# Four-direction selective scan, then attention and spectral-filter convolution, in fp32

A Trainium2 kernel in Tile, and a series of changes to it. Each change is traced through the code, then its result is given.

The generator `layer0` runs the selective scan for four batches: for each `(k, c)` in `ORDER` and each state `n`, `unit` builds `dA` and `s`, scans them on the Vector engine and multiplies by `bC`, and TensorE transposes the products into `y[h]`. The generators in `side`, `ahead` and `later` slip epilogues, a batch's `prologue` and its `gate` between these units. `layer1` follows one batch behind with attention and the spectral filters, and it starts batch `b` only when `done[0] > b`. PSUM holds eight banks: two `as`, four `da`, `y0` and `y1`. Dependencies tracked per tile order the engines, and a tile takes a slot of its tag at its first write, once every access to the tile that held the slot has finished.

## The inputs

The reference program's inputs, by name, type and shape:

~~~text
x: float32 [4, 48, 48, 128]
L0_conv_in_proj_w: float32 [512, 128]
L0_conv_conv_w: float32 [256, 1, 3, 3]
L0_conv_conv_b: float32 [256]
L0_conv_x_proj_w: float32 [4, 40, 256]
L0_conv_dt_proj_w: float32 [4, 256, 8]
L0_conv_dt_proj_b: float32 [4, 256]
L0_conv_A_logs: float32 [1024, 16]
L0_conv_Ds: float32 [1024]
L0_conv_norm_g: float32 [256]
L0_conv_norm_b: float32 [256]
L0_conv_out_proj_w: float32 [128, 256]
L1_ffn_sigma: float32 [16]
L1_ffn_phi: float32 [4096, 16]
L1_ffn_M_u: float32 [4, 3, 128, 128]
L1_ffn_M_phi_plus: float32 [4, 16, 128, 128]
L1_ffn_M_phi_minus: float32 [4, 16, 128, 128]
L1_ffn_log_weights: float32 [4]
L1_ffn_gumbel: float32 [4]
~~~

## The kernel

This version passes the check below. Parts that the changes do not touch are left out, as marked.

~~~python
from collections import deque
from contextlib import ExitStack
import concourse.bass as bass
import concourse.tile as tile
from concourse import mybir
from concourse.masks import make_identity
from concourse._compat import with_exitstack
F32 = mybir.dt.float32
AF = mybir.ActivationFunctionType
ALU = mybir.AluOpType
AX = mybir.AxisListType
PSUM = bass.MemoryType.PSUM
DRAM = bass.MemoryType.DRAM
P = 128
B, H, W, C = 4, 48, 48, 128
L = H * W
NJ = L // 256
NT = L // P
D, NS, R, K = 256, 16, 8, 4
NH = D // P
CH = 384
NC = L // CH
NB = CH // P
RW = CH // W
KF = 16
NF = 4
LA = L // 2
SEGS = [(0, 144, 3), (144, 288, 2), (288, 576, 1), (576, 1152, 0)]
LN_EXP_SET = 6
SHIFT = -64.0
RATE = 0.7
NCB = 5
NEAR = 2 * CH + 1
FAR = 2 * NCB * (P + 1)
TT = FAR + CH + 1
SB = 10
HEAD_PE = {n for n in range(NS) if n % 8 not in (0, 3, 6)}
HEAD_C = {(n, 1) for n in range(NS) if n % 8 != 7}
BODY_C = set()
PAIRS = [set(), set(), {0, 2, 4, 6}, {0, 2, 4, 6}]
FAST = {(3, k) for k in range(0, KF, 2)} | {(2, k) for k in range(10, KF, 2)}
AHEAD = 6
TAPS_PE = 2
ZSTEP = 16
YBACK = 10
AHEAD1 = 60.0
PREP = 2
NBC = 5
LAG = 7
@with_exitstack
def hybrid_kernel(ctx: ExitStack, tc: tile.TileContext, a: dict, out: bass.AP):
    nc = tc.nc
    const = ctx.enter_context(tc.tile_pool(name="const", bufs=1))
    l0 = ctx.enter_context(tc.tile_pool(name="l0", bufs=1))
    st = ctx.enter_context(tc.tile_pool(name="st", bufs=1))
    dram = ctx.enter_context(tc.tile_pool(name="dram", bufs=1, space=DRAM))
    psum = ctx.enter_context(tc.tile_pool(name="psum", bufs=1, space=PSUM))
    nc.scalar.add_instruction(mybir.InstLoadActFuncSet(
        name=nc.get_next_instruction_name(), act_func_set_id=LN_EXP_SET))
    def bank(name):
        return psum.tile([P, 512], F32, tag="as", name=name, bufs=2)
    def scratch(name):
        return psum.tile([P, 512], F32, tag="da", name=name, bufs=4)
    ident = const.tile([P, P], F32, name="ident")
    make_identity(nc, ident)
    mhalf = const.tile([P, NT], F32, name="mhalf")
    nc.vector.memset(mhalf, -0.5)
    shift = const.tile([P, 1], F32, name="shift")
    nc.vector.memset(shift, SHIFT)
    def transpose(dst, src, start=True, stop=True):
        n = src.shape[0]
        nc.tensor.matmul(dst, src, ident[:n, :n], is_transpose=True, start=start, stop=stop)
    def load(name, shape, src):
        t = const.tile(shape, F32, name=name)
        nc.sync.dma_start(t, src)
        return t
    win = load("win", [P, 2 * D], a["in_proj_wT"])
    cw = load("cw", [P, NH, 9], a["conv_w"].rearrange("(h p) t -> p h t", p=P))
# ... lines 79 to 81 left out
    A = load("A", [P, K, NH, NS], a["A_logs"].rearrange("(k h p) n -> p k h n", p=P, h=NH))
# ... lines 83 to 88 left out
    dsum = const.tile([P, NH], F32, name="dsum")
# ... lines 90 to 92 left out
    skip = const.tile([P, NH, P], F32, name="skip")
    for h in range(NH):
        nc.vector.tensor_scalar_mul(skip[:, h], ident, dsum[:, h:h + 1])
    ones = const.tile([P, 1], F32, name="ones")
    nc.vector.tensor_add(ones, ident[:, R:R + 1], ident[:, 64 + R:65 + R])
    gmean = const.tile([P, C // 4, 4], F32, name="gmean")
# ... lines 99 to 104 left out
    carry = const.tile([P, NH, NS], F32, name="carry")
    xpad = [const.tile([P, RW + 2, W + 2], F32, name=f"xpad{i}") for i in range(2)]
    for t in xpad:
        nc.vector.memset(t, 0.0)
    t_d = [dram.tile([L, C], F32, name=f"t{b}") for b in range(B)]
    comb_d = dram.tile([KF * 2, 3 * NCB, 2 * P], F32, name="comb_d")
    y_d = [dram.tile([L, D], F32, name=f"y{i}_d") for i in range(3)]
    G_d = dram.tile([KF, P, 2, NF, C], F32, name="G_d")
    Gu_d = dram.tile([P, 3, NF, C], F32, name="Gu_d")
    def in_order(t, k, c):
        v = t if k % 2 == 0 else t.rearrange("p h w -> p w h")
        return v[:, c * RW:(c + 1) * RW, :]
    def as3(t):
        return t.rearrange("p (r w) -> p r w", w=W)
    begun, firsts, xd_d, done, norms = {}, {}, {}, [0], {}
    later = deque()
    spare = [st.tile([P, NJ, 2, C], F32, tag="xn", bufs=2, name=f"spare{q}").rearrange("p J f c -> p (J f c)")
# ... lines 122 to 125 left out
    dAs = [st.tile([P, NJ, 2, C], F32, tag="t", name="dAs0").rearrange("p J f c -> p (J f c)"),
           st.tile([P, L + 2], F32, tag="xnT", name="dAs1"), st.tile([P, L], F32, tag="acc", name="dAs2")]
    dAs = [x[:, i * CH:(i + 1) * CH] for x in dAs for i in range(NC)]
    def take(ring):
        ring.append(ring.pop(0))
        return ring[-1]
    def on_pool(b, n, h):
        return (n, h) in (HEAD_C if b == 0 else BODY_C)
    def in_pairs(b, n):
        return n // 2 in PAIRS[b]
    def sigmoid(e, v):
        nc.scalar.activation(e, v, AF.Exp, scale=-1.0)
        nc.scalar.activation(e, e, AF.Ln, bias=1.0)
        nc.scalar.activation(e, e, AF.Exp, scale=-1.0)
    def x_columns(b, lo, hi, space, name):
        n = (hi - lo) * W
        J = 3 if n == CH else 4
        xt = l0.tile([P, 4, C], F32, tag="xt", bufs=2, name=f"x{name}{b}_{lo}")[:n // J, :J]
        nc.sync.dma_start(xt, a["x"][b, lo * W:hi * W].rearrange("(j p) c -> p j c", p=n // J))
        ps = space(f"xtr{name}{b}_{lo}")
        for j in range(J):
            transpose(ps[:, j * n // J:(j + 1) * n // J], xt[:, j])
        return ps[:, :n]
    def x_normed(b, g, *rows):
        ps = x_columns(b, *rows)
        x = l0.tile([P, (RW + 2) * W], F32, tag="xn", bufs=2, name=f"xn{rows[-1]}{b}_{rows[0]}")[:, :ps.shape[1]]
        nc.scalar.activation(x, ps, AF.Identity, scale=g[:, 3:4], bias=g[:, 4:5])
        return x
    def prologue(b):
        zs_d = dram.tile([P, NH, L], F32, tag="zs", bufs=2, name=f"zs{b}")
        xc = [l0.tile([P, H, W], F32, tag=f"xc{h}", name=f"xc{b}_{h}") for h in range(NH)]
        begun[b] = xc, zs_d
        firsts[b] = {}
        xd_d[b] = [dram.tile([P, L], F32, tag=f"xd{q}", bufs=2, name=f"xd{b}_{q}") for q in range(2)]
        stats = l0.tile([P, NC, 6], F32, tag="gst", name=f"gst{b}")
# ... lines 161 to 163 left out
        mv = l0.tile([P, 2], F32, tag="gmv", name=f"gmv{b}")
        nc.vector.bn_aggr(mv, stats)
        g = l0.tile([P, 5], F32, tag="gg", name=f"gg{b}")
# ... lines 167 to 178 left out
        if b == 0:
            dg = st.tile([P, TT], F32, tag="tt", bufs=4, name="dg")[:, :9 * P].rearrange("p (t c) -> p t c", t=9)
            for t in range(9):
                nc.scalar.mul(dg[:, t], ident, cw[:, 0, t:t + 1])
        for c in range(NC):
            for h in range(NH):
# ... lines 185 to 197 left out
                v = l0.tile([P, CH], F32, tag="w", bufs=3, name=f"v{b}_{h}_{c}")
# ... lines 199 to 209 left out
                e = l0.tile([P, CH], F32, tag="e", bufs=2, name=f"se{b}_{h}_{c}")
                sigmoid(e, v)
                nc.gpsimd.tensor_tensor(xc[h][:, c * RW:(c + 1) * RW, :], as3(e), as3(v), ALU.mult)
                yield
                if h == 0 and c > 1 or b > 0 and h == 0 and c == 1:
                    x_proj(b, 0, c - 1)
            if b == 0 and c == 0:
                x_proj(b, 0, 0)
                for _ in prep(b, 0, 0, firsts[b]):
                    pass
            if b > 0 and c == 2:
                preparing = prep(b, 0, 0, firsts[b])
            if b > 0 and c >= 2:
                next(preparing, None)
        x_proj(b, 0, NC - 1)
        later.append(gate(b, g, zs_d))
    def gate(b, g, zs_d):
        for c in range(NC):
            x = x_normed(b, g, c * RW, (c + 1) * RW, scratch, "z")
            for h in range(NH):
                ps = scratch(f"z{b}_{h}_{c}")
                nc.tensor.matmul(ps[:, :CH], win[:, D + h * P:D + (h + 1) * P], x, start=True, stop=True)
                v = l0.tile([P, CH], F32, tag="w", bufs=3, name=f"zv{b}_{h}_{c}")
                nc.scalar.copy(v, ps[:, :CH])
                e = l0.tile([P, CH], F32, tag="e", bufs=2, name=f"ze{b}_{h}_{c}")
# ... lines 235 to 238 left out
    def x_proj(b, q, c):
        cs = slice(c * CH, (c + 1) * CH)
        ps = scratch(f"xp{b}_{q}_{c}")
        for h in range(NH):
            nc.tensor.matmul(ps[:, :CH], xw[:, h, q, :], in_order(begun[b][0][h], q, c),
                             start=(h == 0), stop=(h == NH - 1))
        xd = l0.tile([P, CH], F32, tag="yt", bufs=3, name=f"xd{b}_{q}_{c}")
        nc.scalar.activation(xd, ps[:, :CH], AF.Identity, bias=ones)
        nc.sync.dma_start(xd_d[b][q][:, cs], xd)
        if b == 0:
            ps = scratch(f"bt{b}_{q}_{c}")
            for j in range(NB):
                transpose(ps[:, j * P:(j + 1) * P], xd[:, j * P:(j + 1) * P])
            nc.scalar.copy(bT[q][:, c], ps[:, :CH].rearrange("p (j r x) -> p j r x", j=NB, r=2)[:, :, :, 32:32 + NS])
    def prep(b, k, c, res):
        q, r0 = k % 2, 64 * (k // 2)
        cs = slice(c * CH, (c + 1) * CH)
        xr = l0.tile([P, CH], F32, tag="xr", bufs=2, name=f"xr{b}_{k}_{c}")[r0:r0 + R + 1]
        nc.sync.dma_start(xr, xd_d[b][q][r0:r0 + R + 1, cs])
        yield
        for h in range(NH):
            ps = scratch(f"dt{b}_{k}_{c}_{h}")
            nc.tensor.matmul(ps[:, :CH], dtw[r0:r0 + R + 1, q, h * P:(h + 1) * P], xr, start=True, stop=True)
            e = l0.tile([P, CH], F32, tag="e", bufs=2, name=f"e{b}_{k}_{c}_{h}")
            nc.scalar.activation(e, ps[:, :CH], AF.Abs)
            r = l0.tile([P, CH], F32, tag="w", bufs=3, name=f"r{b}_{k}_{c}_{h}")
            nc.scalar.activation(r, ps[:, :CH], AF.Relu)
            nc.scalar.activation(e, e, AF.Exp, scale=-1.0)
            u = l0.tile([P, CH], F32, tag="u", bufs=2, name=f"u{b}_{k}_{c}_{h}")
            nc.vector.tensor_scalar_add(u, e, 1.0)
            w = l0.tile([P, CH], F32, tag="w", bufs=3, name=f"w{b}_{k}_{c}_{h}")
            nc.vector.scalar_tensor_tensor(w, u, 1.0, e, ALU.subtract, ALU.subtract)
            nc.vector.tensor_tensor(w, r, w, ALU.subtract)
            dt = l0.tile([P, CH], F32, tag=f"dt{h}", bufs=2, name=f"dt{b}_{k}_{c}_{h}")
            nc.scalar.activation(dt, u, AF.Ln)
            nc.gpsimd.tensor_tensor(dt, dt, w, ALU.add)
            du = l0.tile([P, CH], F32, tag=f"du{h}", bufs=2, name=f"du{b}_{k}_{c}_{h}")
            nc.gpsimd.tensor_tensor(as3(du), as3(dt), in_order(begun[b][0][h], k, c), ALU.mult)
            res[h] = dt, du, take(duTs) if b == 0 else None
            yield
        if b == 0:
            yield
            for h in range(NH):
                ps = scratch(f"dut{b}_{k}_{c}_{h}")
                for j in range(NB):
                    transpose(ps[:, j * P:(j + 1) * P], res[h][1][:, j * P:(j + 1) * P])
                nc.scalar.copy(res[h][2], ps[:, :CH])
                yield
    def y_rows(i, c, h):
        return y_d[i].rearrange("(j p) (h d) -> p h j d", p=P, h=NH)[:, h, c * NB:(c + 1) * NB]
    def y_back(b, i, c):
        yr = [l0.tile([P, CH], F32, tag="yr", bufs=4, name=f"yr{b}_{i}_{c}_{h}") for h in range(NH)]
        for h in range(NH):
            nc.sync.dma_start(yr[h].rearrange("p (j d) -> p j d", j=NB), y_rows(i, c, h))
        return yr
    def epilogue(b, c, y, others, zs_d):
        cs = slice(c * CH, (c + 1) * CH)
        rows = slice(c * NB, (c + 1) * NB)
        xt = l0.tile([P, NB, C], F32, tag="xe", name=f"xr{b}_{c}")
        nc.sync.dma_start(xt, a["x"][b].rearrange("(j p) c -> p j c", p=P)[:, rows])
        pl = []
        for h in range(NH):
            yl = l0.tile([P, CH], F32, tag="yt", bufs=3, name=f"yl{b}_{c}_{h}")
            nc.vector.tensor_tensor(yl, y[h][:, :CH], others[0][h], ALU.add)
            nc.gpsimd.tensor_tensor(yl, yl, others[1][h], ALU.add)
            pl.append(yl)
        yield
        mv = l0.tile([P, NB, 2], F32, tag="emv", bufs=2, name=f"emv{b}_{c}")
        for j in range(NB):
            stats = l0.tile([P, NH, 6], F32, tag="est", bufs=2, name=f"est{b}_{c}_{j}")
            for h in range(NH):
                nc.vector.bn_stats(stats[:, h], pl[h][:, j * P:(j + 1) * P])
            nc.vector.bn_aggr(mv[:, j], stats)
        rs = l0.tile([P, NB], F32, tag="ers", bufs=2, name=f"ers{b}_{c}")
        nc.vector.tensor_scalar_add(rs, mv[:, :, 1], 1e-5)
        nc.gpsimd.tensor_tensor(rs, rs, mhalf[:, :NB], ALU.pow)
        yield
        zs = [l0.tile([P, CH], F32, tag="e", bufs=2, name=f"zr{b}_{c}_{h}") for h in range(NH)]
        yg = []
        for h in range(NH):
            nc.sync.dma_start(zs[h], zs_d[:, h, cs])
            for j in range(NB):
                js = slice(j * P, (j + 1) * P)
                nc.vector.tensor_scalar(pl[h][:, js], pl[h][:, js], mv[:, j, 0:1], rs[:, j:j + 1],
                                        ALU.subtract, ALU.mult)
            ps = scratch(f"eb{b}_{c}_{h}")
            for j in range(NB):
                transpose(ps[:, j * P:(j + 1) * P], pl[h][:, j * P:(j + 1) * P])
            g = l0.tile([P, CH], F32, tag="u", bufs=2, name=f"yg{b}_{c}_{h}")
            nc.scalar.activation(g, ps[:, :CH], AF.Identity, scale=ng[:, h:h + 1], bias=nb[:, h:h + 1])
            nc.gpsimd.tensor_tensor(g, g, zs[h], ALU.mult)
            yg.append(g)
            yield
        ps = scratch(f"eo{b}_{c}")
        for j in range(NB):
            for h in range(NH):
                nc.tensor.matmul(ps[:, j * C:(j + 1) * C], yg[h][:, j * P:(j + 1) * P], ow[:, h, :],
                                 start=(h == 0), stop=(h == NH - 1))
        xf = xt.rearrange("p j c -> p (j c)")
        nc.vector.tensor_tensor(xf, xf, ps[:, :NB * C], ALU.add)
        nc.sync.dma_start(t_d[b].rearrange("(j p) c -> p j c", p=P)[:, rows], xt)
        yield
    ORDER = [(k, c) for k in (0, 1, 3, 2) for c in (range(NC) if k < 2 else reversed(range(NC)))]
    def unit(b, k, c, n, h, dt, du, duT, bB, bC, dB):
        name = f"{b}_{k}_{c}_{n}_{h}"
        rev = k >= 2
        first, last = (NC - 1, 0) if rev else (0, NC - 1)
        pool_c = on_pool(b, n, h)
        if dB is not None:
            dA = take(dAs)
            s = psum.tile([P, 512], F32, tag="as" if h == 0 else "da", bufs=2 if h == 0 else 4, name=f"s{name}")[:, :CH]
            for j in range(NB):
                js = slice(j * P, (j + 1) * P)
                nc.tensor.matmul(s[:, js], duT[:, js], dB[:, j], start=True, stop=True)
        else:
            dA = psum.tile([P, 512], F32, tag="da", bufs=4, name=f"h{name}")[:, :CH]
            s = l0.tile([P, CH], F32, tag="s", bufs=SB, name=f"s{name}")
            nc.gpsimd.tensor_tensor(s, du, bB, ALU.mult)
        nc.scalar.activation(dA, dt, AF.Exp, scale=A[:, k, h, n:n + 1])
        in_sbuf, in_psum = (dA, s) if dB is not None else (s, dA)
        hs = in_sbuf if pool_c else in_psum
        init = 0.0 if c == first else carry[:, h, n:n + 1]
        way = slice(None, None, -1 if rev else 1)
        nc.vector.tensor_tensor_scan(hs[:, way], dA[:, way], s[:, way], init, ALU.mult, ALU.add)
        end = 0 if rev else CH - 1
        if pool_c:
            if c != last:
                nc.vector.tensor_copy(carry[:, h, n:n + 1], hs[:, end:end + 1])
            nc.gpsimd.tensor_tensor(hs, hs, bC, ALU.mult)
        else:
            nc.vector.tensor_tensor(in_sbuf, hs, bC, ALU.mult)
            if c != last:
                nc.scalar.copy(carry[:, h, n:n + 1], hs[:, end:end + 1])
        return in_sbuf
    def layer0():
        side, ahead = deque(), deque()
        def step(queue):
            while queue:
                try:
                    next(queue[0])
                    return
                except StopIteration:
                    queue.popleft()
        def finish(queue):
            while queue:
                step(queue)
        waiting, ends, side_y = [], [], [None] * NH
        def add_up(keep):
            while len(waiting) > keep:
                s, y, h, start, stop, more = waiting.pop(0)
                for j in range(NB):
                    transpose(y[:, j * P:(j + 1) * P], s[:, j * P:(j + 1) * P], start and j == 0,
                              stop and j == NB - 1)
                if start and more is not None:
                    for j in range(NB):
                        nc.tensor.matmul(y[:, j * P:(j + 1) * P], more[:, j * P:(j + 1) * P], skip[:, h],
                                         start=False, stop=False)
                if stop:
                    ends.pop(0)(h)
        def end_of(b, k, c, y, others):
            def end(h):
                if k == ORDER[-1][0]:
                    side_y[h] = y[h]
                    if h == NH - 1:
                        side.append(epilogue(b, c, list(side_y), others, begun[b][1]))
                    return
                yt = l0.tile([P, CH], F32, tag="yt", bufs=3, name=f"yt{b}_{k}_{c}_{h}")
                if k < 2:
                    nc.scalar.copy(yt, y[h][:, :CH])
                    nc.sync.dma_start(y_rows(k, c, h), yt.rearrange("p (j d) -> p j d", j=NB))
                    return
                nc.vector.tensor_tensor(yt, y[h][:, :CH], others[0][h], ALU.add)
                by_column = y_d[2].rearrange("(r w) (h d) -> w r h d", w=W, h=NH)
                for i in range(RW):
                    for j in range(NB):
                        lo, hi = max(i * H, j * P), min((i + 1) * H, (j + 1) * P)
                        if lo < hi:
                            nc.sync.dma_start(by_column[c * RW + i, lo - i * H:hi - i * H, h],
                                              yt[lo - j * P:hi - j * P, j * P:(j + 1) * P])
            return end
        start0 = prologue(0)
        for _ in range(NC + 1 + AHEAD * NH):
            next(start0)
        ahead.append(start0)
        for b in range(B):
            xc = begun[b][0]
            ready = None
            for i, (k, c) in enumerate(ORDER):
                now, ready, preparing = firsts[b] if i == 0 else ready, {}, None
                q, rev = k % 2, k // 2
                y = [psum.tile([P, 512], F32, tag=f"y{h}", name=f"y{b}_{k}_{c}_{h}") for h in range(NH)]
# ... lines 430 to 432 left out
                for n in range(NS):
                    if n == YBACK and k >= 2:
                        others.extend(y_back(b, x, c) for x in ((1,) if k == 3 else (0, 2)))
                    if i + 1 < len(ORDER):
                        if n == 0 and ORDER[i + 1] == (1, 0):
                            for j in range(NC):
                                x_proj(b, 1, j)
                        if n == PREP:
                            preparing = prep(b, *ORDER[i + 1], ready)
                        if n >= PREP and n % 2 == 0:
                            next(preparing, None)
                        if n == NS // 2 and i + 2 == len(ORDER) and 0 < b < B - 1:
                            ahead.append(prologue(b + 1))
                    src = xd_d[b][q].rearrange("(r s n) l -> r s n l", r=2, s=4)[rev, 2:, n, c * CH:(c + 1) * CH]
                    bB = dB = None
                    if b == 0 and n in HEAD_PE:
                        dB = st.tile([P, NB, P], F32, tag="U", bufs=5, name=f"dB{b}_{k}_{c}_{n}")
                        for j in range(NB):
                            nc.scalar.mul(dB[:, j], ident, bT[q][:, c, j, rev, n:n + 1])
                    else:
                        bB = l0.tile([P, CH], F32, tag="bB", bufs=3, name=f"bB{b}_{k}_{c}_{n}")
                        nc.sync.dma_start(bB, src[0].partition_broadcast(P))
                    bC = l0.tile([P, CH], F32, tag="bC", bufs=NBC, name=f"bC{b}_{k}_{c}_{n}")
                    nc.sync.dma_start(bC, src[1].partition_broadcast(P))
                    for h in range(NH):
                        s = unit(b, k, c, n, h, *now[h], bB, bC, dB)
                        pair = in_pairs(b, n)
                        if pair and n % 2 == 0:
                            held[h] = s
                            continue
                        if pair:
                            nc.gpsimd.tensor_tensor(held[h], held[h], s, ALU.add)
                            s = held[h]
                        more = None
                        if k == ORDER[0][0]:
                            more = xc[h].rearrange("p h w -> p (h w)")[:, c * CH:(c + 1) * CH]
                        waiting.append((s, y[h], h, n == 0 or (pair and n == 1), n == NS - 1, more))
                        add_up(LAG)
                    step(side)
                    step(ahead)
                    if n % 2 or b == 0:
                        step(ahead)
                    if n % ZSTEP == ZSTEP - 1:
                        step(later)
                    yield 1.0 / (NS * len(ORDER))
            add_up(0)
            finish(side)
            finish(ahead)
            done[0] = b + 1
            if b == 0:
                for _ in prologue(1):
                    yield 0.002
    def weights():
        sm = lambda n, w: st.tile([P, w], F32, tag=f"w_{n}", name=n)
# ... lines 487 to 508 left out
        ws = st.tile([P, KF, NF], F32, tag="w_ws", name="ws")
        for i in range(NF):
            nc.vector.tensor_scalar_mul(ws[:, :, i], sg, wts[:, i:i + 1])
        ph = st.tile([P, TT], F32, tag="tt", bufs=4, name="ph")[:2 * KF, :LA]
        nc.sync.dma_start(ph, a["phi"].rearrange("k q l -> (k q) l")[:, :LA])
        lag = lambda m: ph[:, LA - P * (m + 1):LA - P * (m - 1)]
        both = st.tile([P, TT], F32, tag="tt", bufs=4, name="both")[:2 * KF, :6 * 2 * P].rearrange(
# ... lines 516 to 522 left out
        for i in range(3):
            comb = st.tile([P, TT], F32, tag="tt", bufs=4, name=f"comb{i}")[:2 * KF, :NCB * 2 * P].rearrange(
                "p (j c) -> p j c", j=NCB)
            if i < 2:
                d = [lag(3 * i + 1 + x) for x in range(5)]
            else:
                d = [lag(1), lag(2), both[:, 0], both[:, 1], both[:, 2]]
            nc.vector.tensor_tensor(v, d[1], d[3], ALU.subtract)
# ... lines 531 to 541 left out
        def mix(dst, src, w):
            nc.vector.tensor_scalar_mul(dst[:, 0], src[:, 0], w[:, 0:1])
            for i in range(1, NF):
                nc.vector.scalar_tensor_tensor(dst[:, i], src[:, i], w[:, i:i + 1], dst[:, i - 1],
                                               ALU.mult, ALU.add)
        for k in range(KF):
            mp, ms = (st.tile([P, TT], F32, tag="tt", bufs=4, name=f"{x}{k}")[:, :2 * NF * C].rearrange(
# ... lines 549 to 553 left out
            G = st.tile([P, 2, NF, C], F32, tag="G", bufs=2, name=f"Gw{k}")
# ... lines 555 to 558 left out
        for j in range(3):
            mu = st.tile([P, TT], F32, tag="tt", bufs=4, name=f"mu{j}")[:, :NF * C].rearrange("p (i e) -> p i e", i=NF)
            nc.sync.dma_start(mu, a["M_u"][:, j].rearrange("i d e -> d i e"))
            G = st.tile([P, 2, NF, C], F32, tag="G", bufs=2, name=f"Gu{j}")
# ... lines 563 to 565 left out
    GJ = 3
    GT = 2 * GJ
    def norm_tokens(name, src, dst, g):
        s3, d3 = (t.rearrange("p J f c -> p (J f) c")[:, g * GT:(g + 1) * GT] for t in (src, dst))
        stats = st.tile([P, GT, 6], F32, tag="ln_st", bufs=2, name=f"{name}_st{g}")
        mv = st.tile([P, GT, 2], F32, tag="ln_mv", bufs=2, name=f"{name}_mv{g}")
        rs = st.tile([P, GT], F32, tag="ln_rs", bufs=2, name=f"{name}_rs{g}")
        for i in range(GT):
            nc.vector.bn_stats(stats[:, i], s3[:, i])
            nc.vector.bn_aggr(mv[:, i], stats[:, i])
        nc.vector.tensor_scalar_add(rs, mv[:, :, 1], 1e-5)
        nc.gpsimd.tensor_tensor(rs, rs, mhalf[:, :GT], ALU.pow)
        for i in range(GT):
            nc.vector.tensor_scalar(d3[:, i], s3[:, i], mv[:, i, 0:1], rs[:, i:i + 1], ALU.subtract, ALU.mult)
    def begin1(b, g):
        if b not in norms:
            norms[b] = (st.tile([P, NJ, 2, C], F32, tag="t", name=f"t{b}"),
                        st.tile([P, NJ, 2, C], F32, tag="xn", bufs=2, name=f"xn{b}"),
                        st.tile([P, L + 2], F32, tag="xnT", name=f"xnT{b}"))
        t, xn, xnT = norms[b]
        js = slice(g * GJ, (g + 1) * GJ)
        nc.sync.dma_start(t[:, js], t_d[b].rearrange("(J p f) c -> p J f c", p=P, f=2)[:, js])
        yield
        norm_tokens(f"xn{b}", t, xn, g)
        yield
        xf = xn.rearrange("p J f c -> p (J f) c")
        for c in (2 * g, 2 * g + 1):
            ps = bank(f"xntr{b}_{c}")
            for j in range(NB):
                transpose(ps[:, j * P:(j + 1) * P], xf[:, c * NB + j])
            nc.scalar.copy(xnT[:, c * CH:(c + 1) * CH], ps[:, :CH])
        yield
    def attention(b, t, xn, xnT):
        xn, tf = (x.rearrange("p J f c -> p (J f) c") for x in (xn, t))
        sums = st.tile([P, NT, NC + 1], F32, tag="sums", name=f"sums{b}")
        oT = st.tile([P, L], F32, tag="acc", name=f"oT{b}")
        for c in range(NC):
            cs = slice(c * CH, (c + 1) * CH)
            po = bank(f"o{b}_{c}")
            held = None
            for m in range(NT + 1):
                if m < NT:
                    ps = (scratch if b == B - 1 else bank)(f"s{b}_{c}_{m}")
                    nc.tensor.matmul(ps[:, :CH], xnT[:, m * P:(m + 1) * P], xnT[:, cs], start=True, stop=True)
                    p = st.tile([P, CH], F32, tag="U", bufs=5, name=f"p{b}_{c}_{m}")
                    nc.scalar.activation(p, ps[:, :CH], AF.Exp, bias=shift, accum_out=sums[:, m, c:c + 1])
                if held is not None:
                    nc.tensor.matmul(po[:, :CH], xn[:, m - 1], held, start=(m == 1), stop=(m == NT))
                held = p
                yield 1.28
            nc.scalar.copy(oT[:, cs], po[:, :CH])
        nc.vector.tensor_reduce(sums[:, :, NC:], sums[:, :, :NC], AX.X, ALU.add)
        nc.vector.reciprocal(sums[:, :, NC], sums[:, :, NC])
        for c in range(NC):
            ps = bank(f"otr{b}_{c}")
            for j in range(NB):
                transpose(ps[:, j * P:(j + 1) * P], oT[:, (c * NB + j) * P:(c * NB + j + 1) * P])
# ... lines 623 to 627 left out
    def segments(lo, hi):
        return [(max(lo, x), min(hi, y), s) for x, y, s in SEGS if x < hi and y > lo]
    def taps(t, lo, hi):
        return t[:, TT - 2 - lo:TT - 2 - hi:-1] if hi < TT - 1 else t[:, TT - 2 - lo::-1]
    def comb(t, i, back):
        i *= P + 1
        return t[:, i + 127 + back:(i + back - 1 if i + back else None):-1]
    def near(ps, u, t, g, back, J0, c, start, stop):
        c0, last = c * CH, (c + 1) * NB - 1
        for J in range(J0, last + 1):
            lo = max(c0, J * P)
            nc.tensor.matmul(ps[:, lo - c0:CH], u[:, J, g, :], taps(t, lo - J * P - back, c0 + CH - J * P - back),
                             start=start and J == J0, stop=stop and J == last)
    def ends(ps, u0, u2, t, i, back, start, stop):
        nc.tensor.matmul(ps[:, :P], u2, comb(t, i, back), start=start, stop=False)
        nc.tensor.matmul(ps[:, 2 * P:CH], u0, comb(t, i + 4, back), start=False, stop=stop)
    def middles(ps, us, t, i, back, start, stop):
        for x in range(3):
            nc.tensor.matmul(ps[:, x * P:(x + 1) * P], us[:, x], comb(t, i + 1 + x, back),
                             start=start and x == 0, stop=stop and x == 2)
    def u_sums(dst, u0, u1, u2):
        nc.vector.tensor_tensor(dst[2], u0, u2, ALU.add)
        nc.vector.tensor_tensor(dst[0], dst[2], u1, ALU.add)
        nc.vector.tensor_tensor(dst[1], dst[2], u1, ALU.subtract)
        nc.vector.scalar_tensor_tensor(dst[2], u1, 2.0, u2, ALU.mult, ALU.add)
        nc.vector.scalar_tensor_tensor(dst[2], u0, 4.0, dst[2], ALU.mult, ALU.add)
    ctx_tiles, vs_tiles = [], []
    def fast_tiles(b, u):
        if not ctx_tiles:
            ring = [l0.tile([P, H, W], F32, tag=x, name=f"ring_{x}").rearrange("p h w -> p (h w)")
                    for x in ("xc0", "xc1")]
            n = NCB * (P + 1)
            ctx_tiles.extend(x[:, i * n:(i + 1) * n] for i in range(2) for x in ring)
            vs_tiles.extend(x[:, 2 * n:2 * n + 6 * C].rearrange("p (i c) -> p i c", i=6) for x in ring)
        for g in range(2):
            v = vs_tiles[g]
            nc.vector.tensor_tensor(v[:, :NB], u[:, :NB, g], u[:, NB:2 * NB, g], ALU.add)
            u_sums([v[:, 3 + i] for i in range(3)], *(v[:, i] for i in range(3)))
        return vs_tiles
    def conv_fast(name, u, us, vs, tt, ctx, g, back):
        def full(part, y, ps, whole, u0, u2, us, t, i):
            ends(ps, u0, u2, t, i, back, not whole, True)
            px = scratch(f"c{part}x{name}")
            middles(px, us, t, i, back, True, True)
            m = l0.tile([P, CH], F32, tag="yr", bufs=4, name=f"m{part}{name}")
# ... lines 673 to 675 left out
            pq = l0.tile([P, CH], F32, tag="yt", bufs=3, name=f"pq{part}{name}")
# ... lines 677 to 682 left out
            if whole:
                nc.vector.tensor_tensor(y, y, ps[:, :CH], ALU.add)
            else:
                y, ps = (v[:, :CH].rearrange("p (i c) -> p i c", i=3)[:, ::2] for v in (y, ps))
                nc.vector.tensor_tensor(y, y, ps, ALU.add)
        y = [l0.tile([P, CH], F32, tag="bC", bufs=NBC, name=f"U{name}_0")]
        y += [l0.tile([P, CH], F32, tag="s", bufs=SB, name=f"U{name}_{c}") for c in (1, 2)]
        m = l0.tile([P, CH], F32, tag="bB", bufs=3, name=f"cm{name}")
        full("b", m, bank(f"cb{name}"), False, u[:, NB, g], u[:, 2 * NB - 1, g], us[1][g], tt, 0)
        ps = bank(f"cz{name}")
        near(ps, u, tt, g, back, 2 * NB, 2, True, False)
        full("z", y[2], ps, True, u[:, 0, g], u[:, NB - 1, g], us[0][g], tt, NCB)
# ... lines 695 to 702 left out
    def stu(b, t):
        u = st.tile([P, NJ, 2, C], F32, tag="xn", bufs=2, name=f"u{b}")
        uT = st.tile([P, L + 2], F32, tag="xnT", name=f"uT{b}").rearrange("p (f a) -> p f a", f=2)
# ... lines 706 to 714 left out
        acc = st.tile([P, 2, LA], F32, tag="acc", name=f"acc{b}")
        Gu = [st.tile([P, 2, NF, C], F32, tag="G", bufs=2, name=f"Gu{b}_{i}") for i in range(2)]
# ... lines 717 to 732 left out
        us = st.tile([P, 2, 2, 3, C], F32, tag="us", name=f"us{b}")
# ... lines 734 to 736 left out
        reg = st.tile([P, 2, CH], F32, tag="reg", name=f"reg{b}")
        late = []
        def load_filter(k, columns):
            G = st.tile([P, 2, NF, C], F32, tag="G", bufs=2, name=f"G{b}_{k}")
            nc.sync.dma_start(G, G_d[k])
            t = [st.tile([P, TT], F32, tag="tt", bufs=4, name=f"tt{b}_{k}_{q}") for q in range(2)]
            for q in range(2):
                row = a["phi"][k, q]
                nc.sync.dma_start(t[q][:, TT - columns:],
                                  bass.AP(row.tensor, row.offset + LA + 1 - columns, [[1, P], [1, columns]]))
            return G, t
        def load_combs(dst, k, q, i, n):
            row = comb_d[2 * k + q, i]
            nc.sync.dma_start(dst.rearrange("p (i c) -> p i c", i=n),
                              bass.AP(row.tensor, row.offset, [[1, P], [2 * P, n], [1, P + 1]]))
# ... lines 752 to 764 left out
        def even_odd(f, q):
            return (f + q) % 2, 1 if (q == 1 and f == 0) else 0
        def finish():
            while late:
                project(*late.pop(0))
        vs, in_reg = None, [False, False]
        for k0 in range(0, KF, 2):
            if (b, k0) in FAST:
                if vs is None:
                    vs = fast_tiles(b, u)
                for k in (k0, k0 + 1):
# ... lines 776 to 780 left out
                    for f in range(2):
                        U = []
# ... lines 783 to 792 left out
            for c, f in [(c, f) for c in range(2) for f in range(2)] + [(c, f) for f in range(2) for c in (2, 3)]:
# ... lines 794 to 798 left out
                for k, (G, t) in zip((k0, k0 + 1), loaded):
                    for q in range(2):
                        g, back = even_odd(f, q)
                        name = f"{b}_{k}_{f}_{q}_{c}"
                        ps = bank(f"cv{name}")
                        if c < 2:
                            near(ps, u, t[q], g, back, 0, c, True, True)
                        elif c == 2:
                            near(ps, u, t[q], g, back, 2 * NB, 2, True, False)
                            for x in range(2):
                                ends(ps, u[:, x * NB, g], u[:, x * NB + 2, g], t[q], NCB * (1 - x), back, False, x == 1)
                        else:
                            for x in range(2):
                                middles(ps, us[x][g], t[q], NCB * (1 - x), back, x == 0, x == 1)
                        U = st.tile([P, CH], F32, tag="U", bufs=5, name=f"U{name}")
# ... lines 814 to 830 left out
        for J in range(NJ):
            ps = bank(f"ot{b}_{J}")
            for f in range(2):
                transpose(ps[:, f * P:(f + 1) * P], acc[:, f, J * P:(J + 1) * P])
            o = st.tile([P, CH], F32, tag="U", bufs=5, name=f"o{b}_{J}")[:, :2 * C]
            nc.vector.tensor_copy(o, ps[:, :2 * C])
            nc.sync.dma_start(dst[:, J], o.rearrange("p (f c) -> p f c", f=2))
            yield 0.22
    T1 = 828.0
    def layer1():
        setup = weights()
        for b in range(B):
            while done[0] <= b:
                yield None
            if b not in norms:
                for g in range(NJ // GJ):
                    for _ in begin1(b, g):
                        yield b
            t, xn, xnT = norms[b]
            w = 0.0
            for i, x in enumerate(attention(b, t, xn, xnT)):
                w += x
                if i % 5 == 4:
                    next(setup, None)
                yield b + w / T1
            for _ in setup:
                yield b + w / T1
            for x in stu(b, t):
                w += x
                if w > T1 - AHEAD1 and done[0] > b + 1 and b + 1 not in norms:
                    for g in range(NJ // GJ):
                        for _ in begin1(b + 1, g):
                            pass
                yield b + w / T1
    first, second = layer0(), layer1()
    ahead, behind = 0.0, None
    for x in first:
        ahead += x
        while done[0] and (behind is None or behind < (ahead - 1.0) * RATE):
            behind = next(second)
            if behind is None:
# ... lines 872 to 874 left out
def kernel(**inputs):
    import numpy as np
    import concourse.bacc as bacc
    from concourse.bass_utils import run_bass_kernel_spmd
    i = {n: np.asarray(v) for n, v in inputs.items()}
# ... lines 880 to 913 left out
    for n, v in lay.items():
        arrays[f"in_{n}"] = v = np.ascontiguousarray(v)
        aps[n] = nc.dram_tensor(f"in_{n}", v.shape, mybir.dt.from_np(v.dtype), kind="ExternalInput").ap()
    out = nc.dram_tensor("out_0", (B, L, C), F32, kind="ExternalOutput").ap()
    with tile.TileContext(nc, schedule_with_timeline_sim=True) as tc:
        hybrid_kernel(tc, aps, out)
    r = run_bass_kernel_spmd(nc, [arrays], core_ids=[0])
    return r.results[0]["out_0"].reshape(B, H, W, C)
~~~

## The check

Each version is built for the chip and then run in the instruction-level simulator with its race detector on. The run must end, and the outputs must be finite and agree with the reference within bounds. A version can fail by a data race (a PSUM bank conflict among them), a semaphore race, a deadlock, NaN or inf, wrong values, a read of memory that it has not written, or a refusal by the build. The simulator fills memory that was never written with NaN and refuses most reads of bytes that still belong to an earlier tile. Tile gives a tile its slot at its first write; tiles of one tag take their slots in the order in which the code first writes them, while other ready work may be reordered; a deadlock over slots is found when the kernel is built.

## Change 1, to the kernel above

This one passes the check and is taken as given; some later changes start from it.

~~~diff
--- before.py
+++ after.py
@@ -43,7 +43,6 @@
 TAPS_PE = 2
 ZSTEP = 16
 YBACK = 10
-AHEAD1 = 60.0
 PREP = 2
 NBC = 5
 LAG = 7
@@ -58,9 +57,9 @@
     nc.scalar.add_instruction(mybir.InstLoadActFuncSet(
         name=nc.get_next_instruction_name(), act_func_set_id=LN_EXP_SET))
     def bank(name):
-        return psum.tile([P, 512], F32, tag="as", name=name, bufs=2)
+        return psum.tile([P, 512], F32, tag="as", name=name, bufs=3)
     def scratch(name):
-        return psum.tile([P, 512], F32, tag="da", name=name, bufs=4)
+        return psum.tile([P, 512], F32, tag="da", name=name, bufs=3)
     ident = const.tile([P, P], F32, name="ident")
     make_identity(nc, ident)
     mhalf = const.tile([P, NT], F32, name="mhalf")
@@ -346,12 +345,12 @@
         pool_c = on_pool(b, n, h)
         if dB is not None:
             dA = take(dAs)
-            s = psum.tile([P, 512], F32, tag="as" if h == 0 else "da", bufs=2 if h == 0 else 4, name=f"s{name}")[:, :CH]
+            s = psum.tile([P, 512], F32, tag="as", bufs=3, name=f"s{name}")[:, :CH]
             for j in range(NB):
                 js = slice(j * P, (j + 1) * P)
                 nc.tensor.matmul(s[:, js], duT[:, js], dB[:, j], start=True, stop=True)
         else:
-            dA = psum.tile([P, 512], F32, tag="da", bufs=4, name=f"h{name}")[:, :CH]
+            dA = psum.tile([P, 512], F32, tag="da", bufs=3, name=f"h{name}")[:, :CH]
             s = l0.tile([P, CH], F32, tag="s", bufs=SB, name=f"s{name}")
             nc.gpsimd.tensor_tensor(s, du, bB, ALU.mult)
         nc.scalar.activation(dA, dt, AF.Exp, scale=A[:, k, h, n:n + 1])
@@ -605,7 +604,7 @@
             held = None
             for m in range(NT + 1):
                 if m < NT:
-                    ps = (scratch if b == B - 1 else bank)(f"s{b}_{c}_{m}")
+                    ps = bank(f"s{b}_{c}_{m}")
                     nc.tensor.matmul(ps[:, :CH], xnT[:, m * P:(m + 1) * P], xnT[:, cs], start=True, stop=True)
                     p = st.tile([P, CH], F32, tag="U", bufs=5, name=f"p{b}_{c}_{m}")
                     nc.scalar.activation(p, ps[:, :CH], AF.Exp, bias=shift, accum_out=sums[:, m, c:c + 1])
@@ -857,7 +856,7 @@
                 yield b + w / T1
             for x in stu(b, t):
                 w += x
-                if w > T1 - AHEAD1 and done[0] > b + 1 and b + 1 not in norms:
+                if w > T1 - 100.0 and done[0] > b + 1 and b + 1 not in norms:
                     for g in range(NJ // GJ):
                         for _ in begin1(b + 1, g):
                             pass
~~~

## Change 2, to the kernel above

~~~diff
--- before.py
+++ after.py
@@ -294,7 +294,7 @@
     def epilogue(b, c, y, others, zs_d):
         cs = slice(c * CH, (c + 1) * CH)
         rows = slice(c * NB, (c + 1) * NB)
-        xt = l0.tile([P, NB, C], F32, tag="xe", name=f"xr{b}_{c}")
+        xt = l0.tile([P, 4, C], F32, tag="xt", bufs=2, name=f"xr{b}_{c}")[:, :NB]
         nc.sync.dma_start(xt, a["x"][b].rearrange("(j p) c -> p j c", p=P)[:, rows])
         pl = []
         for h in range(NH):
~~~

This change allocates the epilogue's `xt` as the first `NB` blocks of a tile in the two-buffer tag `xt`, which `x_columns` also uses, instead of its own tag `xe`. Two things are to be checked: whether `x_columns` and the epilogue can always get an `xt` slot while an epilogue holds one across its yields, and whether the sliced `xt` still flattens to `xf` in the layout that `ps` has.

`x_columns` fills its `xt` by one DMA, reads it in three or four transposes and returns `ps[:, :n]`. The tile never leaves the call, and the call contains no yield. `epilogue` writes its `xt` before its first yield and reads it last in the store to `t_d[b]`. `step` advances only `queue[0]` and pops it at `StopIteration`, so at most one epilogue is open. A claim by `x_columns` therefore meets at most one held slot, and a claim by an epilogue meets none. With two slots, the earliest writer in code order always finds one whose users all stand before it, so no circle forms.

Both tiles are `[P, 4, C]` with `bufs=2`. The slice `[:, :NB]` keeps blocks 0 to 2, with step 128, so `"p j c -> p (j c)"` is one run of 384 floats with element `(j, c)` at `128 * j + c`. The matmuls put block `j` at `ps[:, j * C:(j + 1) * C]`, the same place. Load, addition and store name only these 384 floats; the fourth block is never read.

Verdict: it passes the check.

Result: the version passed the check.

## Change 3, on top of change 1

~~~diff
--- before.py
+++ after.py
@@ -604,7 +604,7 @@
             held = None
             for m in range(NT + 1):
                 if m < NT:
-                    ps = bank(f"s{b}_{c}_{m}")
+                    ps = (scratch if b == B - 1 else bank)(f"s{b}_{c}_{m}")
                     nc.tensor.matmul(ps[:, :CH], xnT[:, m * P:(m + 1) * P], xnT[:, cs], start=True, stop=True)
                     p = st.tile([P, CH], F32, tag="U", bufs=5, name=f"p{b}_{c}_{m}")
                     nc.scalar.activation(p, ps[:, :CH], AF.Exp, bias=shift, accum_out=sums[:, m, c:c + 1])
~~~

This change puts the attention scores of the last batch back in `scratch`, tag `da`, which now has three buffers, while other batches keep `bank`. Two things are to be checked: whether every earlier `da` tile can be released without waiting on these scores, and whether each score tile `ps` is read by its `Exp` before its slot passes to a later one.

`while done[0] <= b: yield None` holds the attention of batch 3 until `done[0]` is 4. `layer0` sets that after `finish(side)` and `finish(ahead)` of its last batch. `unit` makes its last read of `dA` inside its own call, and `x_proj`, `prep`, `gate` and `epilogue` read each `scratch` tile out before they yield. The loop of `layer1` also exhausts `stu` of batch 2 first. The readers of every earlier `da` tile therefore stand before the first score and need none of the scores.

In step `m` one matmul writes `ps[:, :CH]`, and the `Exp` that reads all 384 columns follows before `yield 1.28`. Six chunks of 18 scores make 108 tiles over three slots, yet in code order none is live when the next is claimed. A slot passes on only after that `Exp` has finished. Each score is one matmul with `start=True` over 1,536 bytes; the Trainium skill's PSUM page gives a bank 2 KiB and says such a matmul overwrites. The accumulator `po` stays in `as`.

Verdict: it passes the check.

Result: the version passed the check.

## Change 4, on top of change 3

~~~diff
--- before.py
+++ after.py
@@ -463,7 +463,7 @@
                             nc.gpsimd.tensor_tensor(held[h], held[h], s, ALU.add)
                             s = held[h]
                         more = None
-                        if k == ORDER[0][0]:
+                        if k == ORDER[-1][0]:
                             more = xc[h].rearrange("p h w -> p (h w)")[:, c * CH:(c + 1) * CH]
                         waiting.append((s, y[h], h, n == 0 or (pair and n == 1), n == NS - 1, more))
                         add_up(LAG)
~~~

This change adds the skip term, the matmul of `more` with `skip[:, h]`, in direction `k == ORDER[-1][0]` instead of `k == ORDER[0][0]`. Two things are to be checked: whether the natural-order chunk of `xc` matches the token order of `y[h]` in that direction, and whether every such read of `xc` can finish before `prologue(b + 1)` needs the single slots of `xc0` and `xc1`.

For `k = 2`, `q` is 0, and `way` reverses only the scan, so each column of `s` stays at its token. Chunk `c` is eight rows of 48, so the flattened `xc[h]` from `c * CH` names the same 384 tokens as `y[h]`. The order matches.

This direction ends with `ORDER[23]`, `(2, 0)`. In batch 1, `prologue(2)` is queued in `ORDER[22]` at `n == NS // 2` and gets 12 `step(ahead)` calls there. Start-up budgets `NC + 1 + AHEAD * NH` calls: seven of lead-in, then one per `(c, h)`. Call 8 writes chunk 0 of the new `xc0`, and call 11 emits `x_proj(2, 0, 0)`, both before `(2, 0)` begins.

The new `xc0` waits for its tag's one slot, held by batch 1's tile. That tile waits for the skip matmul of `(2, 0)`, which accumulates behind the transposes of the `n = 0` products. Those need `dA`, a `da` tile written in code order behind the `ps` of `x_proj`. The matmul that writes that `ps` reads the new `xc0`. The circle is closed: deadlock.

Verdict: it deadlocks.

Result: the version deadlocked.

~~~text
DeadlockException: Deadlock detected!
Tile yr1_0_0_0_27193 (needed by I-27195, InstDMACopy from kernel.py::291) is waiting for a slot of tag 'yr' of pool 'l0' (bufs=4); all of that tag's slots are held by yr1_0_1_0_26252, yr1_0_1_1_26253, yr1_2_1_0_26256, yr1_2_1_1_26257.
Tile xr1_0_27413 (needed by I-27414, InstDMACopy from kernel.py::297) is waiting for a slot of tag 'xe' of pool 'l0' (bufs=1); all of that tag's slots are held by xr1_1_26839.
Tile xw2_31_26778 (needed by I-26779, InstDMACopy from kernel.py::143) is waiting for a slot of tag 'xt' of pool 'l0' (bufs=2); all of that tag's slots are held by xw2_15_26556, xw2_23_26679.
[cut]
~~~

## Change 5, on top of change 1

~~~diff
--- before.py
+++ after.py
@@ -293,7 +293,7 @@
     def epilogue(b, c, y, others, zs_d):
         cs = slice(c * CH, (c + 1) * CH)
         rows = slice(c * NB, (c + 1) * NB)
-        xt = l0.tile([P, NB, C], F32, tag="xe", name=f"xr{b}_{c}")
+        xt = l0.tile([P, 4, C], F32, tag="xt", bufs=2, name=f"xr{b}_{c}")[:, :NB]
         nc.sync.dma_start(xt, a["x"][b].rearrange("(j p) c -> p j c", p=P)[:, rows])
         pl = []
         for h in range(NH):
~~~

This change moves the epilogue's `xt` from its own tag `xe` into the two-buffer tag `xt` shared with `x_columns`, using the first `NB` blocks. Two things are to be checked: whether the sliced tile gives the DMAs and `xf` the same elements as before, and whether sharing `xt` across the epilogue's yields, with three `da` slots, leaves no circular wait between the epilogue and `x_columns`.

The new tile is `[P, 4, C]`, and `[:, :NB]` leaves `[P, 3, C]` with step 128 between blocks and 1 inside them. Both DMAs take exactly this shape, because `rows` spans `NB` blocks. `xf` merges it into 384 adjacent floats, block `j` at `128 * j`, where `ps[:, :NB * C]` has its block `j`. The elements are the same.

Across its yields an epilogue holds one `xt`. It holds no `da` slot there: each `eb` tile is read by its `Identity` activation and `eo` by the final addition before the next yield. `step` runs only `queue[0]`, so one epilogue is open at a time. `x_columns` has no yield and returns only `ps`, so its own `xt` dies in the call. At most two `xt` tiles are live, for two slots. The PSUM tile of `x_columns` takes its slot at the first transpose, which already reads a loaded `xt`, so it never holds a `da` slot while waiting for `xt`. Each claim therefore finds a slot whose users all stand before it in code order, so neither side can wait on the other in a ring.

Verdict: it passes the check.

Result: the version passed the check.

## Change 6, on top of change 5

~~~diff
--- before.py
+++ after.py
@@ -463,7 +463,7 @@
                             nc.gpsimd.tensor_tensor(held[h], held[h], s, ALU.add)
                             s = held[h]
                         more = None
-                        if k == ORDER[0][0]:
+                        if k == ORDER[-1][0]:
                             more = xc[h].rearrange("p h w -> p (h w)")[:, c * CH:(c + 1) * CH]
                         waiting.append((s, y[h], h, n == 0 or (pair and n == 1), n == NS - 1, more))
                         add_up(LAG)
@@ -604,7 +604,7 @@
             held = None
             for m in range(NT + 1):
                 if m < NT:
-                    ps = bank(f"s{b}_{c}_{m}")
+                    ps = (scratch if b == B - 1 else bank)(f"s{b}_{c}_{m}")
                     nc.tensor.matmul(ps[:, :CH], xnT[:, m * P:(m + 1) * P], xnT[:, cs], start=True, stop=True)
                     p = st.tile([P, CH], F32, tag="U", bufs=5, name=f"p{b}_{c}_{m}")
                     nc.scalar.activation(p, ps[:, :CH], AF.Exp, bias=shift, accum_out=sums[:, m, c:c + 1])
~~~

This change adds the skip term in direction `ORDER[-1][0]` instead of `ORDER[0][0]`, and puts the last batch's attention scores in `scratch`. Two things are to be checked: whether the later reads of `xc` can all finish before `prologue(b + 1)` needs the slots of `xc0` and `xc1`, and whether the three `da` slots are free of waits on later work when the last attention begins.

`prep` for `(2, 0)` makes its `xc` reads at `n` 4 and 6 of `ORDER[22]`. The moved skip matmul for `(2, 0)` comes in `ORDER[23]`: with `LAG = 7`, its `n = 0` entry for `h = 0` is popped at `n = 3`. During batch 1, `prologue(2)` is queued at `n = 8` of `ORDER[22]` and stepped 12 times there. Start-up's `NC + 1 + AHEAD * NH` allots seven lead-in calls and one per `(c, h)`, so call 8 writes the new `xc0` and call 11 emits `x_proj(2, 0, 0)`.

The new `xc0` needs the one slot that batch 1's tile keeps until that skip matmul. The matmul follows the transposes of the `n = 0` products, which need `dA`. In `da`, that `dA` is written after the `ps` of `x_proj`, which reads the new `xc0`. The circle closes; ten `s` slots fill with five values of `n`.

The attention of batch 3 waits for `done[0]` to be 4, and each score is read by `Exp` in its own step. It adds no wait on later work, and the deadlock comes two batches earlier.

Verdict: it deadlocks.

Result: the version deadlocked.

~~~text
DeadlockException: Deadlock detected!
Tile yr1_0_0_0_27193 (needed by I-27195, InstDMACopy from kernel.py::291) is waiting for a slot of tag 'yr' of pool 'l0' (bufs=4); all of that tag's slots are held by yr1_0_1_0_26252, yr1_0_1_1_26253, yr1_2_1_0_26256, yr1_2_1_1_26257.
Tile xw2_31_26778 (needed by I-26779, InstDMACopy from kernel.py::143) is waiting for a slot of tag 'xt' of pool 'l0' (bufs=2); all of that tag's slots are held by xw2_15_26556, xw2_23_26679.
Tile xc2_0_26176 (needed by I-26437, InstTensorTensor from kernel.py::211) is waiting for a slot of tag 'xc0' of pool 'l0' (bufs=1); all of that tag's slots are held by xc1_0_12654.
Tile xc2_1_26177 (needed by I-26456, InstTensorTensor from kernel.py::211) is waiting for a slot of tag 'xc1' of pool 'l0' (bufs=1); all of that tag's slots are held by xc1_1_12655.
[cut]
~~~
